# A change to a kernel

A Trainium2 kernel in raw Bass. Each change is traced through the code before it is run; then its result is given, and at the end why.

## The inputs

The reference program's inputs, by name, type and shape:

~~~text
x: float32 [64, 32, 256]
ctx_1024: float32 [64, 257, 128]
mask_BxS2_bf1: bool [64, 257]
L0_xattn_Wq: float32 [256, 2048]
L0_xattn_Wk: float32 [128, 1024]
L0_xattn_Wv: float32 [128, 1024]
L0_xattn_Wo: float32 [2048, 256]
L0_attn_Wqkv_w: float32 [768, 256]
L0_attn_Wqkv_b: float32 [768]
L0_attn_out_w: float32 [256, 256]
L0_attn_out_b: float32 [256]
L0_ffn_router_w: float32 [64, 256]
L0_ffn_w_gate: float32 [64, 256, 96]
L0_ffn_w_up: float32 [64, 256, 96]
L0_ffn_w_down: float32 [64, 96, 256]
L1_xattn_Wq: float32 [256, 2048]
L1_xattn_Wk: float32 [128, 2048]
L1_xattn_Wv: float32 [128, 2048]
L1_xattn_Wo: float32 [2048, 256]
L1_xattn_gq: float32 [128]
L1_xattn_gk: float32 [128]
L1_attn_wq_codes: float32 [256, 2048]
L1_attn_wq_scales: float32 [8, 2048]
L1_attn_bq: float32 [2048]
L1_attn_wk_codes: float32 [256, 2048]
L1_attn_wk_scales: float32 [8, 2048]
L1_attn_bk: float32 [2048]
L1_attn_wv_codes: float32 [256, 2048]
L1_attn_wv_scales: float32 [8, 2048]
L1_attn_bv: float32 [2048]
L1_attn_wo_codes: float32 [2048, 256]
L1_attn_wo_scales: float32 [64, 256]
L1_attn_bo: float32 [256]
L1_ffn_gate_w: float32 [256, 8]
L1_ffn_fc1_w: float32 [8, 256, 256]
L1_ffn_fc1_b: float32 [8, 256]
L1_ffn_fc2_w: float32 [8, 256, 256]
L1_ffn_fc2_b: float32 [8, 256]
L1_ffn_alpha: float32 [8]
~~~

## The kernel

This version passes the check below. Parts that the changes do not touch are left out, as marked.

~~~python
from contextlib import ExitStack
import concourse.bass as bass
from concourse import mybir
ALU = mybir.AluOpType
ACT = mybir.ActivationFunctionType
F32 = mybir.dt.float32
U32 = mybir.dt.uint32
AX_X = mybir.AxisListType.X
P = 128
B, T, D = 64, 32, 256
S2, DC = 257, 128
H, HD = 16, 128
KVH = 8
AH, AD = 16, 16
# ... lines 15 to 18 left out
NC = D // P
NT = B * T // P
BT = P // T
KEYS = B * S2
LN_EPS = 1e-5
SCALE = float(HD) ** -0.5
SLOTS = E0 * CAP
FOLDED = NC * P + D
# ... lines 27 to 41 left out
    def __init__(self, eng, sem, base=0, passed=None):
        self.eng, self.sem, self.base, self.passed, self.n = eng, sem, base, passed, 0
    def __call__(self, ins, alone=False):
# ... lines 45 to 49 left out
def apart(eng, passed):
    eng.sem_inc(passed, 1)
# ... lines 52 to 64 left out
    def take(self):
        if self.stage % 2:
            self.lowest += 1
            return self.lowest - 1
        self.highest -= 1
        return self.highest
# ... lines 71 to 78 left out
    def sb(self, name, shape, dt=F32):
        return self.ctx.enter_context(self.nc.sbuf_tensor(f"{self.name}_{name}", shape, dt))
    def ps(self, name, shape=(P, 512), dt=F32):
        return self.ctx.enter_context(self.nc.psum_tensor(f"{self.name}_{name}_ps", list(shape), dt))
    def sem(self, name):
        if not self.began:
            SIDES.next_stage()
            self.began = True
        return self.ctx.enter_context(self.nc.semaphore(f"{self.name}_{name}", num=SIDES.take()))
# ... lines 88 to 95 left out
        sc = Scope(nc, ctx, "in")
        QUARTERS = 4
        HQ, KVQ = H // QUARTERS, KVH // QUARTERS
        wq, wo = sc.sb("wq", [P, NC, H * HD]), sc.sb("wo", [P, H, D])
        wk, wv = sc.sb("wk", [P, KVH * HD]), sc.sb("wv", [P, KVH * HD])
        wT = sc.sb("wT", [P, 2, 4 * P])
        turned_ps, prod_ps = [sc.ps(f"turned{n}") for n in range(2)], [sc.ps(f"prod{n}") for n in range(2)]
        x_loaded, padded, zeroed, made = sc.sem("x_loaded"), sc.sem("padded"), sc.sem("zeroed"), sc.sem("made")
        loaded = [sc.sem(f"loaded{q}") for q in range(QUARTERS)]
        turned, wT_ready, multiplied, kept = sc.sem("turned"), sc.sem("wT_ready"), sc.sem("multiplied"), sc.sem("kept")
# ... lines 106 to 168 left out
class KeyNorms:
    NQ = H * HD // 512
    HQ = H // NQ
    PAIR = 2
    def __init__(self, sc, ident, ctxT, wk, stats, sums, rk_dram, chunks, banks=NQ, spans=(), groups=()):
        self.ident, self.ctxT, self.wk, self.stats, self.sums, self.rk_dram = ident, ctxT, wk, stats, sums, rk_dram
# ... lines 175 to 210 left out
    def square(self, act, c):
        n = self.rows(c)
        for q in range(1, self.NQ, 2):
            m = self.order[c] * self.NQ + q
            act.wait_ge(self.keyed, m + 1)
            for h in range(self.HQ):
                keys = self.key_ps[m % self.banks][0:n, h * HD:(h + 1) * HD]
                ins = act.activation(keys, keys, ACT.Square, accum_out=self.sums[0:n, c, h * self.NQ + q:h * self.NQ + q + 1])
            ins.then_inc(self.act_took, 1)
    def root(self, act, k, from_act=True):
        a, b = self.spans[k]
        n = self.rows(b - 1)
        act.wait_ge(self.summed, k + 1)
# ... lines 224 to 227 left out
    def keep(self, act, j):
# ... lines 229 to 233 left out
        act.activation(self.rkT[:, j % 2, 0:n], self.rk_ps[0:H, 0:n], ACT.Copy).then_inc(self.rk_kept, 1)
# ... lines 235 to 242 left out
    def begin_dve(self, dve):
        dve.memset(self.eps[:, :], LN_EPS).then_inc(self.eps_set, 1)
    def add_up(self, dve, k, first=None, from_dve=True):
# ... lines 246 to 252 left out
        if k:
            dve.wait_ge(self.summed, k)
# ... lines 255 to 260 left out
        ins.then_inc(self.summed, 1)
# ... lines 262 to 286 left out
def cross_attention(nc, I, layer, x_sb, ident, ctxT, folded, spare, rk_dram, last_cols, pairs, slots_all=None,
                    weights_all=None, slot_out=None, after=None, head=None, slot_rows=None, held=None):
    with ExitStack() as ctx:
        sc = Scope(nc, ctx, f"xa{layer}")
        G = 2
        NB = G * BT
        R = H * T // P
        HR = H // R
        ST = NB * R
        ITERS = NT // G
        N = G * P
        HP = H // 2
        RING, SCALES = (8, 4) if layer else (4, 2)
        ROWS = 8
        CTX_AHEAD = 4
        EARLY, EXP_AHEAD = 2, 4
        SR, AHEAD, ROWS_AT_ONCE = (10, 6, 2) if layer else (8, 4, 1)
# ... lines 304 to 308 left out
        PRE = (SCALES - 1) * R
        assert S2 == KB * P + 1 and 2 * KB == R and R <= AHEAD <= 2 * R and SR % ROWS_AT_ONCE == 0
        NQ = H * HD // 512
        wq = spare[:, :].rearrange("p (c n) -> p c n", c=NC) if layer else None
        head = head or first_rows(sc)
        stats, mv, rstd, xn = (head[n] for n in ("stats", "mv", "rstd", "xn"))
        minus_half, xnT = sc.sb("minus_half", [P, G * H]), sc.sb("xnT", [P, NC, N])
        qT = sc.sb("qT", [P, NB, H, T]) if layer else spare[:, :].rearrange("p (b h t) -> p b h t", b=NB, h=H)
# ... lines 317 to 327 left out
        if layer == 0:
            mask = sc.sb("mask", [P, B, S2], mybir.dt.uint8)
            mask_rows, any_row = sc.sb("mask_rows", [B, S2], mybir.dt.uint8), sc.sb("any_row", [B, 1])
            any_diag, ones, any_key = sc.sb("any_diag", [B, B]), sc.sb("ones", [B, P]), sc.sb("any_key", [P, B])
            valid, bias = sc.sb("valid", [P, S2]), sc.sb("bias", [P, 2, S2])
            last_key = sc.sb("last_key", [P, ROWS, DC])
# ... lines 334 to 341 stand in the diff
            got = next_rows(ctxT)
# ... lines 343 to 345 left out
        misc_ps = [sc.ps(f"misc{n}") for n in range(2)]
        score_ps = [sc.ps(f"score{n}") for n in range(2)]
        probsT_ps = [sc.ps(f"probsT{n}") for n in range(2)]
# ... lines 349 to 352 left out
        last_ready, rows_loaded, ones_set = sc.sem("last_ready"), sc.sem("rows_loaded"), sc.sem("ones_set")
        passed, act_passed, pool_passed = sc.sem("passed"), sc.sem("act_passed"), sc.sem("pool_passed")
# ... lines 355 to 360 left out
        dve_chain, pool_chain = sc.sem("dve_chain"), sc.sem("pool_chain")
# ... lines 362 to 368 stand in the diff
        probs_ready, turned, turned_kept = sc.sem("probs_ready"), sc.sem("turned"), sc.sem("turned_kept")
# ... lines 370 to 374 left out
        def _(sp):
            sc.clear_next(sp)
            if layer == 0:
# ... lines 378 to 417 left out
                sp.wait_ge(cleared, 16 * (ITERS * CLEARS + 1))
# ... lines 419 to 422 left out
            def items(i, codes=False):
                for b in range(NB):
# ... lines 425 to 428 left out
                    sp.wait_ge(weighed, item * R)
                    for j in range(HR):
                        src = rk_dram[bass.ds(item, 1), :, j * R:(j + 1) * R, :].rearrange("a c r s -> (a c) (r s)")
                        sp.dma_start(key_scale[j * T:(j + 1) * T, b % SCALES, :, :].rearrange("p r s -> p (r s)"),
                                     src.unsqueeze(1).broadcast_to([RK_COPIES, T // RK_COPIES, R * S2])
                                     ).then_inc(kscale_loaded[b % SCALES], 16)
                    if codes and b in (1, 3):
                        after.load_codes(sp, ("wq", "wk")[b // 2], i, codes_ahead)
            for g in range(SA_GROUPS):
# ... lines 438 to 444 stand in the diff
            sp.wait_ge(weighed, ITERS * ST + PRE)
            for g in range(SA_GROUPS):
                after.load_codes(sp, "wv", g, codes_ahead)
# ... lines 448 to 450 left out
        def _(pe):
            def turn_x(g):
                pe.wait_ge(normed, g * G + G)
                if not isinstance(g, int) or g > 0:
                    pe.wait_ge(added, (g - 1) * G)
                for t in range(G):
                    for c in range(NC):
# ... lines 458 to 470 stand in the diff
                pe.wait_ge(added, i * G)
                pe.wait_ge(ctx_kept, i * NB + b)
                for k in range(KB):
# ... lines 474 to 483 stand in the diff
                    for c in range(NC):
                        ins = pe.matmul(misc_ps[hp % 2][:, j * N:(j + 1) * N], folded[:, 2 * hp + j, c * P:(c + 1) * P],
                                        xnT[:, c, :], start=(c == 0), stop=(c == NC - 1))
                ins.then_inc(q_made, 1)
            def score(i, s):
                b, r = s // R, s % R
                pe.wait_ge(weighed, i * ST + (s - 1 + PRE))
# ... lines 491 to 497 left out
            def turn(i, s):
                pe.wait_ge(probs_ready, i * ST + s + 1)
                pe.wait_ge(turned_kept, i * ST + max(s - 1, 0))
                for k in range(KB):
                    ins = pe.transpose(probsT_ps[s % 2][:, k * P:(k + 1) * P], probs[:, s % SR, k * P:(k + 1) * P], ident[:, :])
                ins.then_inc(turned, 1)
            def mix(i, m):
                b, half, k = m // (2 * KB), m // KB % 2, m % KB
                if k == 0:
                    pe.wait_ge(turned_kept, i * ST + (b * R + (half + 1) * (R // 2)))
# ... lines 508 to 516 left out
            def project(i, t, heads):
                if heads.start == 0:
                    pe.wait_ge(mix_kept, i * NB + (t + 1) * BT)
                for h in heads:
                    ins = pe.matmul(misc_ps[t][:, 0:D], mixT[:, h, t * P:(t + 1) * P], folded[:, h, NC * P:FOLDED],
                                    start=(h == 0), stop=(h == H - 1))
# ... lines 523 to 531 stand in the diff
                        score(i, s + AHEAD)
                    if s >= LAG:
                        mix(i, s - LAG)
                    if layer == 0 and s % R == 2 and not (last and s // R + CTX_AHEAD >= NB):
                        turn_ctx(i, s // R + CTX_AHEAD)
                    if s == ST - 3 and not last:
                        turn_x(i + 1)
                rest = list(range(ST - LAG, ST))
                if last:
                    for m in rest:
                        mix(i, m)
                    for t in range(G):
# ... lines 544 to 556 stand in the diff
                    score(i + 1, s)
                    if s == 1:
                        project(i, 0, range(H // 2, H))
                    if s == R - 1 and AHEAD > R:
                        project(i, 1, range(H // 2))
                project(i, 1, range(H // 2 if AHEAD > R else 0, H))
            pe.sem_inc(mixed, RING)
# ... lines 564 to 573 stand in the diff
                    pe.wait_ge(keys_loaded[b], 32)
                    for k in range(KB):
# ... lines 576 to 578 left out
            if layer == 0:
                pe.wait_ge(any_ready, 2)
                pe.wait_ge(ones_set, 1)
                pe.matmul(misc_ps[1][:, 0:B], ones[:, :], any_diag[:, :], start=True, stop=True).then_inc(any_spread, 1)
# ... lines 583 to 589 left out
            iteration(ITERS - 1, True)
        @block.scalar
        def _(act):
            def keep_xnT(g):
# ... lines 594 to 607 stand in the diff
                               misc_ps[0][:, :].rearrange("p (h b t) -> p h b t", h=2, t=T), ACT.Copy
                               ).then_inc(q_kept_act, 1)
            def exp(i, s):
                b, col = s // R, slice(s % SR, s % SR + 1)
                if layer == 0:
                    act.wait_ge(weighed, i * ST + s + 1 + PRE)
# ... lines 614 to 620 stand in the diff
                b, r = s // R, s % R
                if r == 0:
                    act.wait_ge(mixed, i * NB + max(b - 1, 0) + RING)
                act.wait_ge(turned, i * ST + s + 1)
                act.activation(probsT[:, b % 2, :, r * P:(r + 1) * P],
                               probsT_ps[s % 2][:, 0:KB * P].rearrange("p (k n) -> p k n", k=KB), ACT.Copy
                               ).then_inc(turned_kept, 1)
# ... lines 628 to 636 left out
            def iteration(i, last):
                for s in range(ST):
# ... lines 639 to 641 left out
                    if s >= 2 * R and s % R == 0:
                        keep_mix(i, s // R - 2)
                    if s == ST - 3 and not last:
                        keep_xnT(i + 1)
                keep_mix(i, NB - 2)
# ... lines 647 to 669 stand in the diff
                act.wait_ge(last_ready, 1)
            with act.Fori(0, ITERS - 1) as i:
                iteration(i, False)
            iteration(ITERS - 1, True)
        @block.vector
        def _(dve):
            FIRST = 1 + EXP_AHEAD // ROWS_AT_ONCE
            LINKS = 1 + ST // ROWS_AT_ONCE
            TAKES = G * K0 // (HP // 2)
# ... lines 679 to 685 left out
            def normalize(g):
                dve.wait_ge(rstd_ready, g + 1)
                dve.wait_ge(x_turned, g)
# ... lines 689 to 702 stand in the diff
                if layer == 0:
                    if r == 0:
                        dve.wait_ge(bias_ready, i * NB + b + 1)
# ... lines 706 to 712 stand in the diff
                dve.wait_ge(turned, i * ST + max(s - SR + 1, 0))
                dve.wait_ge(scored, i * ST + s + 1)
                apart(dve, passed)
                dve.tensor_tensor_reduce(out=probs[:, s % SR, :], in0=score_ps[s % 2][:, 0:S2], in1=other, scale=1.0,
                                         scalar=start, op0=op, op1=pick, accum_out=top[:, col]).then_inc(weighed, 1)
            def shift_rows(i, first):
                b, r, cols = first // R, first % R, slice(first % SR, first % SR + ROWS_AT_ONCE)
# ... lines 720 to 726 stand in the diff
                    weigh(i, s)
                if layer == 1:
                    shift_rows(i, first)
            def share_out(i, first, link):
                dve.wait_ge(exped, i * ST + (first + ROWS_AT_ONCE))
# ... lines 732 to 736 left out
            def add(i, t):
                dve.wait_ge(projected, i * G + t + 1)
                tile = x_sb[:, bass.ds(i * G + t, 1), :].rearrange("p a d -> p (a d)")
                dve.tensor_tensor(tile, tile, misc_ps[t][:, 0:D], ALU.add).then_inc(added, 1)
            def take(j, n):
                t, k = n % G, n // G
                tile = x_sb[:, bass.ds((j + 1) * G + t, 1), :].rearrange("p a d -> p (a d)")
                if n == 0:
                    dve.wait_ge(gathered, j * (16 * G * K0) + 16 * K0)
                if k:
                    dve.wait_ge(taken[t], j * K0 + k)
                dve.scalar_tensor_tensor(out=tile, in0=got[:, t, k, :], scalar=weights_all[:, bass.ds(((j + 1) * G + t) * K0 + k, 1)],
                                         in1=tile, op0=ALU.mult, op1=ALU.add).then_inc(taken[t], 1)
# ... lines 750 to 784 left out
            dve.sem_inc(weighed, PRE)
# ... lines 786 to 801 left out
            if layer == 0:
                dve.wait_ge(last_turned, 1)
                dve.tensor_copy(last_cols[:, :], score_ps[0][:, 0:B])
                dve.tensor_copy(every_last, score_ps[0][:, 0:B]).then_inc(last_kept, 1)
# ... lines 806 to 810 left out
                dve.tensor_copy(any_key[:, :], misc_ps[1][:, 0:B]).then_inc(any_ready, 1)
# ... lines 812 to 818 left out
            assert link.n == FIRST, link.n
            with dve.Fori(0, ITERS - 2 if layer else ITERS - 1) as i:
                iteration(i, False, layer == 1)
            if layer == 1:
                iteration(ITERS - 2, False, False)
# ... lines 824 to 831 stand in the diff
                link(pool.tensor_scalar(rstd[:, :], mv[:, :, 1], LN_EPS, None, ALU.add))
                pool.tensor_tensor(rstd[:, :], rstd[:, :], minus_half[:, 0:G], ALU.pow).then_inc(rstd_ready, 1)
            def mask_bias(i, b, link):
                pool.wait_ge(bias_ready, i * NB + b)
                pool.wait_ge(weighed, (i * NB + b) * R)
                apart(pool, pool_passed)
                link(pool.tensor_copy(valid[:, :], mask[:, bass.ds(i * NB + b, 1), :].rearrange("p a s -> p (a s)")),
                     alone=True)
                pool.tensor_scalar(bias[:, b % 2, :], valid[:, :], 1.0, -1e30, ALU.subtract, ALU.mult
                                   ).then_inc(bias_ready, 1)
            def less_last(i, b):
# ... lines 843 to 845 left out
                apart(pool, pool_passed)
# ... lines 847 to 866 stand in the diff
                for b in range(NB):
# ... lines 868 to 900 left out
            pool.memset(minus_half[:, :], -0.5).then_inc(begun, 1)
            pool.wait_ge(begun, 1)
            link = Chain(pool, pool_chain, 0, pool_passed)
            if layer == 0:
                norm_scale(0, link)
            else:
                pool.sem_inc(rstd_ready, 1)
# ... lines 908 to 913 stand in the diff
            if layer == 0:
                for n in range(RING):
                    pool.sem_inc(keys_stored[n], 16)
                pool.memset(ones[:, :], 1.0).then_inc(ones_set, 1)
# ... lines 918 to 926 left out
            if layer == 1:
                pool.wait_ge(gathered, (ITERS - 2) * (16 * G * K0) + 16 * K0)
def next_rows(ctxT):
    return ctxT[:, 2 * SA_WEIGHT:2 * SA_WEIGHT + 2 * K0 * D].rearrange("p (g k d) -> p g k d", g=2, k=K0)
def key_scales(ctxT):
    R = H * T // P
# ... lines 933 to 941 left out
def self_attention(nc, I, x_sb, ident, folded, wk_next, router):
    with ExitStack() as ctx:
        sc = Scope(nc, ctx, "sa0")
        HC = AH // NC
        w_rows, out_rows = held_weights(wk_next)
        wT, outT = sc.sb("wT", [P, NC, 3 * D]), sc.sb("outT", [P, NC, D])
        bias_qkv, bias_out = sc.sb("bias_qkv", [P, 3 * NC]), sc.sb("bias_out", [P, D])
        head_mask = sc.sb("head_mask", [P, HC])
        stats, mv, rstd, minus_half = sc.sb("stats", [P, 6]), sc.sb("mv", [P, 2]), sc.sb("rstd", [P, 1]), sc.sb("minus_half", [P, 1])
        xn, xnT = sc.sb("xn", [P, D]), sc.sb("xnT", [P, 2, NC, P])
# ... lines 952 to 955 left out
        flips = sc.sb("flips", [P, 2, AH, T])
        mix_rows, mixT = sc.sb("mix_rows", [P, D]), sc.sb("mixT", [P, NC, P])
        score_ps = [sc.ps(f"score{n}", [P, AH, T]) for n in range(2)]
# ... lines 959 to 968 left out
        rows_ready, mix_turned = sc.sem("rows_ready"), sc.sem("mix_turned")
# ... lines 970 to 974 left out
        def behind(n):
            return not isinstance(n, int) or n >= 0
# ... lines 977 to 996 left out
        def _(pe):
# ... lines 998 to 1026 left out
            def mix(n, odd):
                pe.wait_ge(flipped, n + 1)
                pe.wait_ge(v_kept, n + 1)
                pe.wait_ge(rows_ready, n)
# ... lines 1031 to 1038 left out
            def turn_mix(n):
                pe.wait_ge(rows_ready, n + 1)
# ... lines 1041 to 1240 left out
def route(nc, I, x_sb, ident, router, slots_all, weights_all, slot_rows, norms_of, w_in, w_out, next_loads):
    with ExitStack() as ctx:
        sc = Scope(nc, ctx, "rt")
        RING = 4
        routerT = sc.sb("routerT", [P, NC, E0])
        upto, ones, slot_base = sc.sb("upto", [P, P]), sc.sb("ones", [P, P]), sc.sb("slot_base", [P, E0])
        stats, mv, rstd, minus_half = sc.sb("stats", [P, 2, 6]), sc.sb("mv", [P, 2, 2]), sc.sb("rstd", [P, 2]), sc.sb("minus_half", [P, 1])
        xn, xnT = sc.sb("xn", [P, RING, D]), sc.sb("xnT", [P, NC, P])
        prob, rest, chosen, before = (sc.sb(n, [P, E0]) for n in ("prob", "rest", "chosen", "before"))
        gate, code, picked = sc.sb("gate", [P, E0]), sc.sb("code", [P, E0]), sc.sb("picked", [P, K0, E0])
        top, best, scale = sc.sb("top", [P, 1]), sc.sb("best", [P, K0]), sc.sb("scale", [P, 4])
# ... lines 1252 to 1462 left out
        both, u = slice(2 * t, 2 * t + 2), t % EXPERT_RING
# ... lines 1464 to 1469 left out
def experts(nc, I, ident, slot_rows, slot_out, norms_of, w_in, w_out, part_in):
    with ExitStack() as ctx:
        sc = Scope(nc, ctx, "ex")
# ... lines 1473 to 1490 left out
        turned, rowsT_ready, mid_made, gated, hidden_ready = (sc.sem(n) for n in (
            "turned", "rowsT_ready", "mid_made", "gated", "hidden_ready"))
# ... lines 1493 to 1518 left out
        def _(pe):
            def turn(t):
# ... lines 1521 to 1527 left out
                ins.then_inc(turned, 1)
            def middle(t):
# ... lines 1530 to 1534 left out
                for e in range(PAIR):
                    own = slice(e * CAP, (e + 1) * CAP)
# ... lines 1537 to 1545 left out
            def finish(t):
# ... lines 1547 to 1549 left out
                for e in range(PAIR):
                    own = slice(e * CAP, (e + 1) * CAP)
# ... lines 1552 to 1571 left out
        def _(act):
            def keep_rowsT(t):
                if t > 1:
                    act.wait_ge(mid_made, t - 1)
                act.wait_ge(turned, t + 1)
# ... lines 1577 to 1653 left out
def first_rows(sc, xn=None):
    G = 2
    return dict(stats=sc.sb("stats", [P, G, 6]), mv=sc.sb("mv", [P, G, 2]), rstd=sc.sb("rstd", [P, G]),
                xn=sc.sb("xn", [P, G, D]) if xn is None else xn)
def bridge(nc, I, x_sb, ident, ctxT, slots_all, weights_all, slot_out, wk, wv, wo, gains, norms_of, folded, wq, head):
    with ExitStack() as ctx:
        sc = Scope(nc, ctx, "br")
        G = 2
        LAST = ALL_CHUNKS - 1
        spans = [(ROOTED, BRIDGE), (BRIDGE, LAST), (LAST, ALL_CHUNKS)]
        groups = [(a, a + 4) for a in range(ROOTED, LAST, 4)] + [(LAST, ALL_CHUNKS)]
# ... lines 1665 to 1671 stand in the diff
        gathered = [sc.pool_dma_sem(f"gathered{u}") for u in range(G + 1)]
# ... lines 1673 to 1691 left out
        def _(pe):
            def turn_head(h):
# ... lines 1694 to 1711 stand in the diff
                for c in CHUNKS.get(h, ()):
                    norms.keys(pe, c)
# ... lines 1714 to 1717 left out
                    norms.turn(pe, j)
        @block.scalar
# ... lines 1720 to 1726 stand in the diff
                for c in CHUNKS.get(h, ()):
                    norms.square(act, c)
# ... lines 1729 to 1735 left out
        def _(dve):
            norms.begin_dve(dve)
            norms.add_up(dve, 0, first=ROUTE_CHUNKS, from_dve=False)
# ... lines 1739 to 1750 stand in the diff
                else:
# ... lines 1752 to 1782 left out
        def _(pool):
# ... lines 1784 to 1793 left out
            pool.tensor_scalar(head["rstd"][:, :], head["mv"][:, :, 1], LN_EPS, None, ALU.add).then_inc(eased, 1)
            pool.wait_ge(eased, 1)
            pool.tensor_tensor(head["rstd"][:, :], head["rstd"][:, :], half[:, :], ALU.pow).then_inc(rstd_ready, 1)
            pool.wait_ge(gathered[G], 16 * K0)
def routed_experts(nc, I, x_sb, ident, ctxT, rk_dram, folded, spare, wk, router, slot_rows, slot_out, slots_all, weights_all, head):
    with ExitStack() as ctx:
        sc = Scope(nc, ctx, "moe")
        wq = spare[:, :].rearrange("p (c n) -> p c n", c=NC)
        stats, sums = sc.sb("kn_stats", [P, ROUTE_CHUNKS, 2, 2, 6]), sc.sb("kn_sums", [P, ALL_CHUNKS, H])
        wv, wo, gains = sc.sb("wv1", [P, H * HD]), sc.sb("wo1", [P, H, D]), sc.sb("gains", [P, 2])
# ... lines 1804 to 1809 left out
        def next_loads(eng, loaded):
            eng.dma_start(gains[:, 0:1], I["L1_xattn_gq"].rearrange("(d a) -> d a", a=1)).then_inc(loaded, 16)
            eng.dma_start(gains[:, 1:2], I["L1_xattn_gk"].rearrange("(d a) -> d a", a=1)).then_inc(loaded, 16)
            eng.dma_start(wq[:, :, :], I["L1_xattn_Wq"].rearrange("(c p) n -> p c n", p=P)).then_inc(loaded, 16)
            eng.dma_start(wv[:, :], I["L1_xattn_Wv"]).then_inc(loaded, 16)
            eng.dma_start(wo[:, :, :], I["L1_xattn_Wo"].rearrange("(h d) n -> d h n", d=HD)).then_inc(loaded, 16)
# ... lines 1816 to 1824 left out
class fp4_weights:
    def __init__(self, I, big, spare):
        self.I = I
        self.wq, self.wk, self.wo, self.wv = (big[:, n * SA_WEIGHT:(n + 1) * SA_WEIGHT] for n in range(4))
        self.scales = spare[:, :].rearrange("p (m c n) -> p m c n", m=SCALE_SLOTS, c=NC)
        self.pieces = [(n, g) for g in range(SA_GROUPS) for n in ("wq", "wk")] + [(n, g) for n in ("wv", "wo") for g in range(SA_GROUPS)]
    def whole(self, name):
        flat = {"wq": self.wq, "wk": self.wk, "wv": self.wv, "wo": self.wo}[name]
# ... lines 1833 to 1854 left out
def self_attention_fp4(nc, I, x_sb, ident, weights, ahead, w, q, expert_rows, expert_ids):
    with ExitStack() as ctx:
        sc = Scope(nc, ctx, "sa1")
        G = 4
        NG = H // G
        wq, wk, wv, wo = (weights.whole(n) for n in ("wq", "wk", "wv", "wo"))
        bias_q, bias_k, bias_v = (sc.sb(n, [P, H]) for n in ("bias_q", "bias_k", "bias_v"))
        bias_out = sc.sb("bias_out", [P, D])
        stats, mv, rstd, minus_half = sc.sb("stats", [P, 6]), sc.sb("mv", [P, 2]), sc.sb("rstd", [P, 1]), sc.sb("minus_half", [P, 1])
        xn, xnT = sc.sb("xn", [P, D]), sc.sb("xnT", [P, NC, P])
        qT, kT, v = sc.sb("qT", [P, H, P]), sc.sb("kT", [P, H, P]), sc.sb("v", [P, H * HD])
        blocks, top, total = sc.sb("blocks", [P, H, T]), sc.sb("top", [P, H]), sc.sb("total", [P, H])
        probsT, mixT = sc.sb("probsT", [P, H, P]), sc.sb("mixT", [P, H, P])
        score_ps = sc.ps("score", [P, H, T])
# ... lines 1869 to 1876 left out
        q_made, q_kept, k_made, k_kept, v_made, v_kept = (sc.sem(n) for n in (
# ... lines 1878 to 1882 left out
        upto, ones = sc.sb("upto", [P, P]), sc.sb("ones", [P, P])
        expert_base, block_start, tile_number = sc.sb("expert_base", [P, E1]), sc.sb("block_start", [P, RT]), sc.sb("tile_number", [P, TILES])
        prob, others, chosen, before, gate, code, picked = (sc.sb("r_" + n, [P, E1]) for n in (
            "prob", "others", "chosen", "before", "gate", "code", "picked"))
# ... lines 1887 to 2093 left out
        def _(dve):
            PLAIN_LINKS, LINKS = 6, 16
# ... lines 2096 to 2312 left out
def last_experts(nc, I, x_sb, ident, out, w, q, expert_rows, expert_ids, expert_out):
    with ExitStack() as ctx:
        sc = Scope(nc, ctx, "ff1")
        FC = F1 // P
        KEPT = 3
        GT = DENSE
# ... lines 2319 to 2323 left out
        minus_half = sc.sb("minus_half", [P, GT])
        stats, mv, rstd = sc.sb("stats", [P, GT, 6]), sc.sb("mv", [P, GT, 2]), sc.sb("rstd", [P, GT])
        xn, xnT = sc.sb("xn", [P, GT, D]), sc.sb("xnT", [P, NC, GT, P])
# ... lines 2327 to 2343 left out
        weighed, weight_turned, weightT_ready, biased, based = (sc.sem(n) for n in (
            "weighed", "weight_turned", "weightT_ready", "biased", "based"))
# ... lines 2346 to 2659 left out
        sc = Scope(nc, ctx, "all")
        x_sb, ident = sc.sb("x", [P, NT + 2, D]), sc.sb("ident", [P, P])
# ... lines 2662 to 2670 left out
            ctxT, folded = big, sc.sb("folded", [P, H, FOLDED])
# ... lines 2672 to 2720 left out
~~~

## The check

Each version is built for the chip and then run in the instruction-level simulator with its race detector on. The run must end, and the outputs must be finite and agree with the reference within bounds. A version can fail by a data race, a semaphore race, a deadlock, NaN or inf, wrong values, a read of memory that it has not written, or a refusal by the build. The simulator fills memory that was never written with NaN and refuses most reads of bytes that still belong to an earlier tile.

## Change 1, to the kernel above

~~~diff
--- before.py
+++ after.py
@@ -334,8 +334,9 @@
             rows, last_rows = held[:, :].rearrange("p (n k d) -> p n k d", n=ROWS, k=KB), sc.sb("last_rows", [B, DC])
             cleared, next_loaded = sc.sem("cleared"), sc.sem("next_loaded")
         else:
-            q_sum, q_rms = sc.sb("q_sum", [P, G, H]), sc.sb("q_rms", [P, G, H])
-            row_scale = sc.sb("row_scale", [P, G, BT, R])
+            plain, squares = sc.sb("plain", [P, 2, 2, N]), folded[:, :, P:2 * P]
+            flips, ones = sc.sb("flips", [P, 2, NB, T]), sc.sb("ones", [P, T])
+            row_scale = sc.sb("row_scale", [P, NB, R])
             key_scale = key_scales(ctxT)
             shift = sc.sb("shift", [P, SR])
             places = sc.sb("places", [P, G, K0], U32)
@@ -362,7 +363,8 @@
         var_ready, rstd_ready, normed = sc.sem("var_ready"), sc.sem("rstd_ready"), sc.sem("normed")
         x_turned, xnT_ready = sc.sem("x_turned"), sc.sem("xnT_ready")
         q_made, q_kept_act, q_kept_dve = sc.sem("q_made"), sc.sem("q_kept_act"), sc.sem("q_kept_dve")
-        n_made, n_squared, rows_ready = sc.sem("n_made"), sc.sem("n_squared"), sc.sem("rows_ready")
+        plain_made, plain_kept, plain_squared, q_kept = (sc.sem(n) for n in ("plain_made", "plain_kept", "plain_squared", "q_kept"))
+        summed, sums_flipped, rows_ready = sc.sem("summed"), sc.sem("sums_flipped"), sc.sem("rows_ready")
         bias_ready = sc.sem("bias_ready")
         scored, exped = sc.sem("scored"), sc.sem("exped")
         weighed, shifted = sc.sem("weighed"), sc.sem("shifted")
@@ -438,7 +440,7 @@
                 items(g, codes=True)
             with sp.Fori(SA_GROUPS, ITERS - 1) as i:
                 items(i)
-            sp.wait_ge(n_made, ITERS * (G * NQ))
+            sp.wait_ge(plain_made, ITERS * HP)
             for m in range(SCALE_SLOTS):
                 after.load_scales(sp, m, scales_ahead)
             items(ITERS - 1)
@@ -458,13 +460,42 @@
                         ins = pe.transpose(misc_ps[0][:, c * N + t * P:c * N + (t + 1) * P],
                                            xn[:, t, c * P:(c + 1) * P], ident[:, :])
                 ins.then_inc(x_turned, 1)
-            def query_norms(g):
-                for m in range(G * NQ):
-                    pe.wait_ge(n_squared, g * (G * NQ) + max(m - 1, 0))
+            def plain_queries(g, hp):
+                if hp >= 2:
+                    pe.wait_ge(plain_kept, g * HP + hp - 1)
+                    pe.wait_ge(plain_squared, g * HP + hp - 1)
+                for j in range(2):
+                    h = 2 * hp + j
                     for c in range(NC):
-                        ins = pe.matmul(misc_ps[m % 2][:, :], xnT[:, c, (m // NQ) * P:(m // NQ + 1) * P],
-                                        wq[:, c, (m % NQ) * 512:(m % NQ + 1) * 512], start=(c == 0), stop=(c == NC - 1))
-                    ins.then_inc(n_made, 1)
+                        ins = pe.matmul(misc_ps[hp % 2][:, j * N:(j + 1) * N], wq[:, c, h * HD:(h + 1) * HD], xnT[:, c, :],
+                                        start=(c == 0), stop=(c == NC - 1))
+                ins.then_inc(plain_made, 1)
+            def turn_queries(g, hp):
+                pe.wait_ge(plain_kept, g * HP + hp + 1)
+                if hp >= 2:
+                    pe.wait_ge(q_kept, g * HP + hp - 1)
+                else:
+                    pe.wait_ge(weighed, g * ST + PRE)
+                for j in range(2):
+                    ins = pe.matmul(score_ps[hp % 2][:, j * N:(j + 1) * N], folded[:, 2 * hp + j, 0:P], plain[:, hp % 2, j, :],
+                                    start=True, stop=True)
+                ins.then_inc(q_made, 1)
+            def sum_squares(g, r):
+                pe.wait_ge(plain_squared, g * HP + 2 * r + 2)
+                if r < 2:
+                    pe.wait_ge(turned_kept, g * ST)
+                for j in range(HR):
+                    pe.matmul(probsT_ps[r % 2][j * T:(j + 1) * T, r // 2 * N:(r // 2 + 1) * N], ones[:, :], squares[:, r % 2 * H // 2 + 2 * j:r % 2 * H // 2 + 2 * j + 2, :],
+                              start=True, stop=True).then_inc(summed, 1)
+            def all_queries(g, behind):
+                plain_queries(g, 0)
+                for hp in range(HP):
+                    if hp + 1 < HP:
+                        plain_queries(g, hp + 1)
+                    turn_queries(g, hp)
+                    if hp % 2:
+                        sum_squares(g, hp // 2)
+                    behind(hp)
             def turn_ctx(i, b):
                 at, half = b % ROWS, b % 2
                 pe.wait_ge(keys_loaded[at], (i * (NB // ROWS) + b // ROWS) * 32 + 32)
@@ -474,10 +505,8 @@
                     ins = pe.transpose(misc_ps[1][:, (half * KB + k) * P:(half * KB + k + 1) * P], rows[:, at, k, :], ident[:, :])
                 ins.then_inc(ctx_turned, 1)
             def queries(g, hp):
-                if layer == 0 and hp == 1 and not isinstance(g, int):
+                if hp == 1 and not isinstance(g, int):
                     pe.wait_ge(ctx_kept, g * NB + CTX_AHEAD)
-                if layer == 1 and hp < 2:
-                    pe.wait_ge(n_squared, g * (G * NQ) + G * NQ - 1 + hp)
                 if hp >= 2:
                     pe.wait_ge(q_kept_dve if hp % 2 else q_kept_act, g * (HP // 2) + hp // 2)
                 for j in range(2):
@@ -523,9 +552,14 @@
                 if heads.stop == H:
                     ins.then_inc(projected, 1)
             def queries_kept(g):
+                if layer == 1:
+                    pe.wait_ge(q_kept, g * HP + HP)
+                    return
                 pe.wait_ge(q_kept_act, g * (HP // 2) + HP // 2)
                 pe.wait_ge(q_kept_dve, g * (HP // 2) + HP // 2)
             def iteration(i, last):
+                if layer == 1:
+                    pe.wait_ge(sums_flipped, i * R + R)
                 for s in range(ST):
                     turn(i, s)
                     if s + AHEAD < ST:
@@ -544,13 +578,16 @@
                         project(i, t, range(H))
                     return
                 pe.wait_ge(xnT_ready, i + 2)
-                if layer == 1:
-                    query_norms(i + 1)
-                for hp in range(HP):
-                    queries(i + 1, hp)
+                def mix_rest(hp):
                     if 1 <= hp <= LAG:
                         mix(i, rest[hp - 1])
-                pe.wait_ge(q_kept_act, (i + 1) * (HP // 2) + HP // 2)
+                if layer == 1:
+                    all_queries(i + 1, mix_rest)
+                else:
+                    for hp in range(HP):
+                        queries(i + 1, hp)
+                        mix_rest(hp)
+                    pe.wait_ge(q_kept_act, (i + 1) * (HP // 2) + HP // 2)
                 project(i, 0, range(H // 2))
                 queries_kept(i + 1)
                 for s in range(AHEAD):
@@ -564,10 +601,11 @@
             turn_x(0)
             pe.wait_ge(xnT_ready, 1)
             if layer == 1:
-                query_norms(0)
-            for hp in range(HP):
-                queries(0, hp)
-            if layer == 0:
+                pe.wait_ge(ones_set, 1)
+                all_queries(0, lambda hp: None)
+            else:
+                for hp in range(HP):
+                    queries(0, hp)
                 pe.wait_ge(last_loaded, 16)
                 pe.transpose(score_ps[0][:, 0:B], last_rows[:, :], ident[0:B, 0:B]).then_inc(last_turned, 1)
                 for b in range(CTX_AHEAD):
@@ -594,14 +632,25 @@
                 act.wait_ge(x_turned, g + 1)
                 act.activation(xnT[:, :, :], misc_ps[0][:, :].rearrange("p (c n) -> p c n", c=NC), ACT.Copy
                                ).then_inc(xnT_ready, 1)
-            def square_queries(g):
-                act.wait_ge(rows_ready, g)
-                for m in range(G * NQ):
-                    act.wait_ge(n_made, g * (G * NQ) + m + 1)
-                    for j in range(H // NQ):
-                        own, h = misc_ps[m % 2][:, j * HD:(j + 1) * HD], m % NQ * (H // NQ) + j
-                        ins = act.activation(own, own, ACT.Square, accum_out=q_sum[:, m // NQ, h:h + 1])
-                    ins.then_inc(n_squared, 1)
+            def square(g, hp):
+                r = hp // 2
+                act.wait_ge(plain_made, g * HP + hp + 1)
+                if not isinstance(g, int) or r >= 2:
+                    act.wait_ge(summed, HR * (g * R + r - 1))
+                at = r % 2 * H // 2 + hp % 2 * 4
+                act.activation(squares[:, at:at + 4, :], misc_ps[hp % 2][:, :].rearrange("p (a n) -> p a n", n=P),
+                               ACT.Square).then_inc(plain_squared, 1)
+            def keep_turned_queries(g, hp):
+                act.wait_ge(q_made, g * HP + hp + 1)
+                act.activation(qT[:, :, 2 * hp:2 * hp + 2, :].rearrange("p b h t -> p h b t"),
+                               score_ps[hp % 2][:, :].rearrange("p (h b t) -> p h b t", h=2, t=T), ACT.Copy).then_inc(q_kept, 1)
+            def all_queries(g, behind):
+                square(g, 0)
+                for hp in range(HP):
+                    if hp + 1 < HP:
+                        square(g, hp + 1)
+                    keep_turned_queries(g, hp)
+                    behind(hp)
             def keep_queries(g, hp):
                 act.wait_ge(q_made, g * HP + hp + 1)
                 act.activation(qT[:, :, 2 * hp:2 * hp + 2, :].rearrange("p b h t -> p h b t"),
@@ -614,7 +663,7 @@
                     scale, least = -1.0, top[:, col]
                 else:
                     act.wait_ge(shifted, i * (ST // ROWS_AT_ONCE) + s // ROWS_AT_ONCE + 1)
-                    scale, least = row_scale[:, b // BT, b % BT, s % R:s % R + 1], shift[:, col]
+                    scale, least = row_scale[:, b, s % R:s % R + 1], shift[:, col]
                 act.activation(probs[:, s % SR, :], probs[:, s % SR, :], ACT.Exp, bias=least,
                                scale=scale, accum_out=total[:, col]).then_inc(exped, 1)
             def keep_turned(i, s):
@@ -647,23 +696,25 @@
                 if last:
                     keep_mix(i, NB - 1)
                     return
-                if layer == 1:
-                    square_queries(i + 1)
-                for hp in range(0, HP, 2):
-                    keep_queries(i + 1, hp)
+                def last_mix(hp):
                     if hp == 4:
                         keep_mix(i, NB - 1)
                 if layer == 1:
-                    act.wait_ge(rows_ready, i + 2)
+                    all_queries(i + 1, last_mix)
+                    act.wait_ge(rows_ready, (i + 2) * R)
+                else:
+                    for hp in range(0, HP, 2):
+                        keep_queries(i + 1, hp)
+                        last_mix(hp)
                 for s in range(EXP_AHEAD):
                     exp(i + 1, s)
             keep_xnT(0)
             if layer == 1:
-                square_queries(0)
-            for hp in range(0, HP, 2):
-                keep_queries(0, hp)
-            if layer == 1:
-                act.wait_ge(rows_ready, 1)
+                all_queries(0, lambda hp: None)
+                act.wait_ge(rows_ready, R)
+            else:
+                for hp in range(0, HP, 2):
+                    keep_queries(0, hp)
             for s in range(EXP_AHEAD):
                 exp(0, s)
             if layer == 0:
@@ -689,14 +740,32 @@
                 for t in range(G):
                     dve.tensor_scalar(xn[:, t, :], x_sb[:, bass.ds(g * G + t, 1), :], mv[:, t, 0:1], rstd[:, t:t + 1],
                                       ALU.subtract, ALU.mult).then_inc(normed, 1)
+            def keep_plain(g, hp):
+                dve.wait_ge(plain_made, g * HP + hp + 1)
+                if not isinstance(g, int) or hp >= 2:
+                    dve.wait_ge(q_made, g * HP + hp - 1)
+                dve.tensor_copy(plain[:, hp % 2, :, :], misc_ps[hp % 2][:, :].rearrange("p (j n) -> p j n", j=2)).then_inc(plain_kept, 1)
+            def flip_sums(g, r):
+                dve.wait_ge(summed, HR * (g * R + r + 1))
+                if not isinstance(g, int) or r >= 2:
+                    dve.wait_ge(rows_ready, g * R + r - 1)
+                dve.transpose(flips[:, r % 2, :, :], probsT_ps[r % 2][:, r // 2 * N:(r // 2 + 1) * N].rearrange("p (b t) -> p b t", t=T)
+                              ).then_inc(sums_flipped, 1)
             def keep_queries(g, more=False):
+                if layer == 1:
+                    for hp in range(HP):
+                        keep_plain(g, hp)
+                        if hp % 2 and hp > 1:
+                            flip_sums(g, hp // 2 - 1)
+                        if more:
+                            for n in range(hp * TAKES // 2, (hp + 1) * TAKES // 2):
+                                take(g, n)
+                    flip_sums(g, R - 1)
+                    return
                 for hp in range(1, HP, 2):
                     dve.wait_ge(q_made, g * HP + hp + 1)
                     dve.tensor_copy(qT[:, :, 2 * hp:2 * hp + 2, :].rearrange("p b h t -> p h b t"),
                                     misc_ps[1][:, :].rearrange("p (h b t) -> p h b t", h=2, t=T)).then_inc(q_kept_dve, 1)
-                    if more:
-                        for n in range(hp // 2 * TAKES, (hp // 2 + 1) * TAKES):
-                            take(g, n)
             def weigh(i, s):
                 b, r = s // R, s % R
                 col = slice(s % SR, s % SR + 1)
@@ -706,7 +775,7 @@
                     other, op, pick, start = bias[:, b % 2, :], ALU.add, ALU.min, 3.4e38
                 else:
                     if s == 0:
-                        dve.wait_ge(rows_ready, i + 1)
+                        dve.wait_ge(rows_ready, i * R + R)
                     if r == 0:
                         dve.wait_ge(kscale_loaded[b % SCALES], i * (16 * HR * NB // SCALES) + 16 * HR * (b // SCALES + 1))
                     other, op, pick, start = key_scale[:, b % SCALES, r, :], ALU.mult, ALU.max, -3.4e38
@@ -720,7 +789,7 @@
                 dve.wait_ge(weighed, i * ST + (first + ROWS_AT_ONCE + PRE))
                 apart(dve, passed)
                 dve.scalar_tensor_tensor(out=shift[:, cols], in0=top[:, cols], scalar=-1.0,
-                                         in1=row_scale[:, b // BT, b % BT, r:r + ROWS_AT_ONCE], op0=ALU.mult, op1=ALU.mult
+                                         in1=row_scale[:, b, r:r + ROWS_AT_ONCE], op0=ALU.mult, op1=ALU.mult
                                          ).then_inc(shifted, 1)
             def weigh_rows(i, first):
                 for s in range(first, first + ROWS_AT_ONCE):
@@ -824,8 +893,8 @@
             iteration(ITERS - 1, True, False)
         @block.gpsimd
         def _(pool):
-            LINKS = 1 + NB if layer == 0 else 1 + 2
-            FIRST = 1 if layer == 0 else 1 + 2
+            LINKS = 1 + NB if layer == 0 else 1 + R
+            FIRST = 1 if layer == 0 else 1 + R
             def norm_scale(g, link):
                 pool.wait_ge(var_ready, g + 1)
                 apart(pool, pool_passed)
@@ -847,20 +916,12 @@
                 pool.tensor_tensor(keys[:, b % RING], rows[:, b % ROWS], last_key[:, b % ROWS, :].unsqueeze(1).broadcast_to([P, KB, DC]), ALU.subtract
                                    ).then_inc(keys_ready, 1)
             def row_scales(g, link):
-                flat = q_rms[:, :, :].rearrange("p g h -> p (g h)")
-                pool.wait_ge(n_squared, g * (G * NQ) + G * NQ)
-                apart(pool, pool_passed)
-                link(pool.tensor_scalar(flat, q_sum[:, :, :].rearrange("p g h -> p (g h)"), 1.0 / HD, LN_EPS,
-                                        ALU.mult, ALU.add))
-                link(pool.tensor_tensor(flat, flat, minus_half[:, :], ALU.pow), alone=True)
-                for b in range(BT):
-                    for j in range(HR):
-                        ins = pool.tensor_scalar(
-                            row_scale[j * T:(j + 1) * T, :, b, :],
-                            q_rms[b * T:(b + 1) * T, :, :].rearrange("p g (r j) -> p g r j", j=HR)[:, :, :, j],
-                            SCALE, None, ALU.mult)
-                ins.then_inc(rows_ready, 1)
-                pool.wait_ge(rows_ready, g + 1)
+                for r in range(R):
+                    pool.wait_ge(sums_flipped, g * R + r + 1)
+                    apart(pool, pool_passed)
+                    link(pool.tensor_scalar(row_scale[:, :, r], flips[:, r % 2, :, 0], LN_EPS * HD, None, ALU.add))
+                    pool.tensor_tensor(row_scale[:, :, r], row_scale[:, :, r], minus_half[:, 0:NB], ALU.pow).then_inc(rows_ready, 1)
+                pool.wait_ge(rows_ready, (g + 1) * R)
                 apart(pool, pool_passed)
             def iteration(i, last, more):
                 link = Chain(pool, pool_chain, i * LINKS + FIRST, pool_passed)
@@ -908,6 +969,7 @@
                 pool.sem_inc(pool_chain, 1)
                 link.n = 1
             if layer == 1:
+                pool.memset(ones[:, :], 1.0).then_inc(ones_set, 1)
                 next_places(1)
                 gather(range(K0, G * K0))
                 pool.wait_ge(gathered, 16 * K0)
@@ -1665,7 +1727,7 @@
         EARLY = (BRIDGE - ROOTED) // 4
         got = sc.sb("got", [P, G, K0, D])
         norms = norms_of(sc, range(BRIDGE, ALL_CHUNKS), banks=4, spans=spans, groups=groups)
-        wT, gain = sc.sb("wT", [P, 2, 4 * P]), sc.sb("gain", [P, 1])
+        wvT, gain = sc.sb("wvT", [P, 2, P]), sc.sb("gain", [P, 1])
         turned_ps, prod_ps = [sc.ps(f"turned{n}") for n in range(2)], sc.ps("prod")
         gain_ready, turned, wT_ready, multiplied, folded_kept = (sc.sem(n) for n in (
             "gain_ready", "turned", "wT_ready", "multiplied", "folded_kept"))
@@ -1694,18 +1756,13 @@
                 at, ps = slice(h * HD, (h + 1) * HD), turned_ps[h % 2]
                 if h > 1:
                     pe.wait_ge(wT_ready, h - 1)
-                for c in range(NC):
-                    pe.transpose(ps[:, c * P:(c + 1) * P], wq[:, c, at], ident[:, :])
-                pe.transpose(ps[:, 2 * P:3 * P], wk[:, at], ident[:, :])
-                pe.transpose(ps[:, 3 * P:4 * P], wv[:, at], ident[:, :]).then_inc(turned, 1)
+                pe.transpose(ps[:, 0:P], wk[:, at], ident[:, :])
+                pe.transpose(ps[:, P:2 * P], wv[:, at], ident[:, :]).then_inc(turned, 1)
             def fold_head(h):
-                w = wT[:, h % 2]
                 pe.wait_ge(wT_ready, h + 1)
                 if h:
                     pe.wait_ge(folded_kept, h)
-                for c in range(NC):
-                    pe.matmul(prod_ps[:, c * P:(c + 1) * P], w[:, c * P:(c + 1) * P], w[:, 2 * P:3 * P], start=True, stop=True)
-                pe.matmul(prod_ps[:, 2 * P:2 * P + D], w[:, 3 * P:4 * P], wo[:, h, :], start=True, stop=True).then_inc(multiplied, 1)
+                pe.matmul(prod_ps[:, 0:D], wvT[:, h % 2], wo[:, h, :], start=True, stop=True).then_inc(multiplied, 1)
             turn_head(0)
             turn_head(1)
             for h in range(H):
@@ -1720,7 +1777,7 @@
         def _(act):
             def keep_folded(h):
                 act.wait_ge(multiplied, h + 1)
-                act.activation(folded[:, h, :], prod_ps[:, 0:FOLDED], ACT.Copy).then_inc(folded_kept, 1)
+                act.activation(folded[:, h, NC * P:FOLDED], prod_ps[:, 0:D], ACT.Copy).then_inc(folded_kept, 1)
             act.wait_ge(norms.eps_set, 1)
             norms.root(act, 0, from_act=False)
             for h in range(H):
@@ -1739,12 +1796,12 @@
             dve.tensor_tensor(gain[:, :], gains[:, 0:1], gains[:, 1:2], ALU.mult).then_inc(gain_ready, 1)
             dve.wait_ge(gain_ready, 1)
             def keep_turned(h):
-                w, ps = wT[:, h % 2], turned_ps[h % 2]
+                ps = turned_ps[h % 2]
                 dve.wait_ge(turned, h + 1)
                 if h > 1:
                     dve.wait_ge(multiplied, h - 1)
-                dve.tensor_scalar(w[:, 0:2 * P], ps[:, 0:2 * P], gain[:, 0:1], None, ALU.mult)
-                dve.tensor_copy(w[:, 2 * P:4 * P], ps[:, 2 * P:4 * P]).then_inc(wT_ready, 1)
+                dve.tensor_scalar(folded[:, h, 0:P], ps[:, 0:P], gain[:, 0:1], None, ALU.mult)
+                dve.tensor_copy(wvT[:, h % 2], ps[:, P:2 * P]).then_inc(wT_ready, 1)
             def add(k, t):
                 if k == 0:
                     dve.wait_ge(gathered[t], 16 * K0)
~~~

### Trace

1. Hunks in order.
- Layer-1 buffers: `q_sum`, `q_rms` go. New are `plain` [P,2,2,N], `squares` = `folded[:, :, P:2*P]`, `flips` [P,2,NB,T], `ones` [P,T], `row_scale` [P,NB,R].
- Semaphores: `n_made`, `n_squared` go; `plain_made`, `plain_kept`, `plain_squared`, `q_kept`, `summed`, `sums_flipped` come.
- SP waits on `plain_made` before `load_scales`.
- PE: `plain_queries` writes `misc_ps`, `turn_queries` writes `score_ps`, `sum_squares` writes `probsT_ps`.
- `queries` becomes layer 0 only; `queries_kept`, `iteration` and the prologue get layer-1 waits.
- ACT: `square` reads `misc_ps` and writes `squares`; `keep_turned_queries` reads `score_ps` and writes `qT`; new `rows_ready` counts and `row_scale` index.
- DVE: `keep_plain` reads `misc_ps`; `flip_sums` reads `probsT_ps`; `take` is redistributed.
- Pool: `LINKS`, `FIRST`, `row_scales`, the `ones` memset.
- `bridge`: `wvT` replaces `wT`; `folded[:, h, 0:P]` takes gain times wk transposed; `keep_folded` writes only `NC*P:FOLDED`.

2. Constants. NC=2, NT=16, BT=4, G=2, NB=8, R=16·32/128=4, HR=4, ST=32, ITERS=8, N=256, HP=8, PRE=(4−1)·4=12 in layer 1, FOLDED=512. Each `misc_ps`, `score_ps`, `probsT_ps` is [128,512] fp32, which is 2 KiB a partition, one whole bank.

3. Who touches `misc_ps[hp % 2]` after the plain matmuls?
- PE: `ins.then_inc(plain_made, 1)` on the last matmul of `plain_queries(g, hp)`.
- ACT `square`: `act.wait_ge(plain_made, g * HP + hp + 1)`, then `summed` only when g is not an int or r ≥ 2, then `act.activation(squares[...], misc_ps[hp % 2][:, :]..., ACT.Square)`.
- DVE `keep_plain`: `dve.wait_ge(plain_made, g * HP + hp + 1)`, then `q_made` only when g is not an int or hp ≥ 2, then `dve.tensor_copy(plain[...], misc_ps[hp % 2][:, :]...)`.

For g=0, hp=0: both engines wait for `plain_made` ≥ 1 and nothing more among the printed lines. Both read all 512 columns on all 128 partitions of `misc_ps[0]`. Does a chain through another engine order them? `plain_kept` is waited on only by PE, and so is `plain_squared`. ACT's earlier instruction is `keep_xnT(0)`, which depends on `x_turned`, not on `keep_plain`. At hp=1 the same holds on `misc_ps[1]` with `plain_made` ≥ 2.

At hp=2: `keep_plain` adds `q_made` ≥ 1, which follows `plain_kept` ≥ 1 through `turn_queries(0,0)`. `square(0,2)` comes after `keep_turned_queries(0,0)`, which waits `q_made` ≥ 1 too. Both are again released by `plain_made` ≥ 3, with neither waiting on the other. The last trip, hp=7, has ACT waiting `summed` ≥ 8 and DVE `q_made` ≥ 6; both are PE signals issued before `plain_queries(0,7)`.

The Trainium skill, page "PSUM — Partial Sum Buffer", states that any two different engines on one bank and quadrant at once raise a collision error, a ScalarE read against a VectorE read included, and that colliding readers get wrong data. The layer-0 code keeps the two apart: ACT's `keep_queries` reads `misc_ps[0]` and DVE's reads `misc_ps[1]`. The new pair shares a bank with no order, from the first trip of layer 1: a PSUM bank conflict. The DVE prologue that calls `keep_queries(0)` is left out.

4. Do `sum_squares` writes meet `flip_sums` reads in `probsT_ps`? r=0 writes bank 0 columns 0:256, r=1 bank 1 columns 0:256, r=2 bank 0 columns 256:512, r=3 bank 1 columns 256:512. `sum_squares(g,2)` waits `plain_squared` ≥ 6 only; it has no wait on `sums_flipped`. In PE order it follows `plain_queries(g,6)` and `turn_queries(g,5)`, whose wait is `plain_kept` ≥ g·8+6. DVE order is `keep_plain(3)`, `flip_sums(0)`, `keep_plain(4)`, `keep_plain(5)`, with `take` calls between them where `more` is true, so that count is posted by a later instruction on DVE's in-order queue, behind `flip_sums(0)`. Likewise `sum_squares(g,3)` follows `turn_queries(g,7)` with `plain_kept` ≥ 8, behind `flip_sums(1)`. The order rests on the queue, not on a completion signal of the flip itself; at most a second, later conflict.

5. Operands of `sum_squares`. `ones` is [128,32], so M=32, and the output sits at partitions 32j. The moving operand is two rows of `squares`, 128 wide with step 512, 256 elements in all, matching N=256 output columns. `square` writes at = r%2·8 + hp%2·4, four rows: index a = 2·j' + token half. For r=0, hp=0 gives rows 0..3 (heads 0, 1) and hp=1 rows 4..7 (heads 2, 3). `sum_squares` j reads rows 2j, 2j+1, head 4r+j. This agrees with the old `(r j)` head split. Each j writes its own quadrant with `start=True`, and per the same PSUM page the cleared region is bank by written quadrant, bits only, so columns 0:256 keep their data.

6. Reuse of `squares`. `square(g,4)` has r=2 and overwrites rows 0..3; it waits `summed` ≥ 4·(4g+1), the four matmuls of r=0. For r=0 of g=1 the wait is 4·3=12, covering r=2 of g=0. `folded[:, :, 128:256]` is no longer written by `bridge` and is read in layer 1 only as `squares`, after `square` wrote it.

7. Deadlock? PE: plain(0), plain(1), turn(0), plain(2), turn(1), sum(0). `plain_queries(2)` needs `plain_kept` ≥ 1 and `plain_squared` ≥ 1, both reachable. `keep_plain(2)` needs `q_made` ≥ 1 from turn(0), issued before plain(2). `flip_sums(0)` after `keep_plain(3)` needs `summed` ≥ 4, from sum(0), which needs `plain_squared` ≥ 2. `turn_queries(0,0)` waits `weighed` ≥ 12, supplied by `dve.sem_inc(weighed, PRE)`; its place against the prologue's `keep_queries(0)` is partly in omitted lines. `flip_sums(g,2)` waits `rows_ready` ≥ 4g+1, posted by Pool after flip 0. No cycle appears among the printed waits.

8. `score_ps` sharing. `turn_queries(i+1, 0)` waits `weighed` ≥ (i+1)·32+12, all 32 weighs of iteration i. hp ≥ 2 waits `q_kept` ≥ g·8+hp−1, the ACT copy of hp−2 in that bank. `queries_kept` waits `q_kept` ≥ g·8+8 before `score`. `iteration` waits `sums_flipped` ≥ 4i+4 before `turn` writes `probsT_ps`, and `sum_squares` r<2 waits `turned_kept` ≥ 32g. These hold.

9. Arithmetic. The 32×32 DVE transpose of a block with equal rows puts token t's sum on partition 32j+t, and column 0 is read. (sum + eps·128)^−0.5 equals SCALE·(sum/128 + eps)^−0.5. `minus_half` has 32 columns, 8 are used. `row_scales` makes one `link` per r, 4 in all, matching 1+R. `take`: with TAKES = 2·K0/4, eight slices of `hp * TAKES // 2` cover 0..4·TAKES as before.

10. `bridge`. `folded[:, h, 0:P]` holds wk transposed, [d, dc], scaled per partition d by `gain`; `turn_queries` contracts it over d with `plain`, which gives the former folded product. `wT_ready` rides on the second DVE instruction, and `wvT[:, h % 2]` is guarded by `multiplied` ≥ h−1. Semaphore count grows by four; the limit in `SIDES` is left out. SBUF grows by about 4 KiB for `plain` and 2 KiB for `flips`, and the total cannot be formed.

11. Weighing. The unordered ACT and DVE reads of `misc_ps[0]` in step 3 have no semaphore between them on any schedule and come at g=0, hp=0 of layer 1, ahead of the weaker case in step 4. Counts and values otherwise close. A refusal for space or for the partition-96 matmul output stays possible but is not shown by printed lines. The forecast is a PSUM bank conflict reported as a data race.

Verdict before the run: it fails with a data race (chance of passing: 22 in 100).

### Result

The version failed with a data race.

~~~text
PsumBankConflict: PSUM bank conflict (core 0): Activation READ(xa1_misc0_ps) and the earlier DVE READ(xa1_misc0_ps) both use PSUM bank 0, partitions 0-31, and nothing orders them: the earlier instruction is DVE instruction #2568 and engine Activation is only synchronized with DVE instructions through #2567.
Prior Instruction I-13867 : DVE TensorCopy wait:S[xa1_plain_made]>=1 out=[dt.float32@xa1_plain_set:[[1024, 128], [1, 512]]] in=[dt.float32@xa1_misc0_ps_set:[[512, 128], [1, 512]]]  update:S[xa1_plain_kept]++1
Current Instruction I-13242 : ACT Activation wait:S[xa1_plain_made]>=1 out=[dt.float32@cross_folded_set+128:[[8192, 128], [512, 4], [1, 128]]] in=[dt.float32@xa1_misc0_ps_set:[[512, 128], [1, 512]], 0, 1, 0] func=ActivationFunctionType.Square  update:S[xa1_plain_squared]++1
~~~

## Trying a fix

Step 3 found this fault. The message's DVE #2568 is `keep_plain(0, 0)` and its Activation is `square(0, 0)`, both released by `xa1_plain_made` at 1 on bank 0. A repair must order every such pair or keep its two reads off one bank; waiting for `plain_kept` in `square` also keeps the matmul order, since that copy itself follows `plain_made`.

~~~diff
--- before.py
+++ after.py
@@ -635,5 +635,5 @@
             def square(g, hp):
                 r = hp // 2
-                act.wait_ge(plain_made, g * HP + hp + 1)
+                act.wait_ge(plain_kept, g * HP + hp + 1)
                 if not isinstance(g, int) or r >= 2:
                     act.wait_ge(summed, HR * (g * R + r - 1))
~~~

Each `square` now starts after the DVE copy of the same bank, and `plain_queries` already waits for both readers before it writes there again. The new edge makes no cycle: `keep_plain(hp)` needs `q_made` from turn hp−2, which needs `q_kept` from the copy of hp−4, earlier on ACT. The count is the one PE uses. The remaining risk is a second fault behind the first, such as the flips in `probsT_ps`, or an order in left-out lines. Chance of passing: 77 in 100.

The patched version passed the check.

The pass confirms that ACT's read now follows DVE's copy; the patched version was not run on a chip. The patch cures the fault. It gives up the overlap of the two reads, and it also puts each `square` behind what DVE's queue holds before that `keep_plain`, such as the `take` calls where `more` is true. "`plain_queries` already waits for both readers" holds only under `if hp >= 2:`; for hp 0 and 1 of a later g, `turn_queries(g, 7)` and `sum_squares(g, 3)` of the previous g have waited for both counts to reach `g * HP + 8`.

## Why change 1 failed

The rule stands in the Trainium skill, page "PSUM — Partial Sum Buffer": two engines may not use one bank and quadrant at once, even when both only read. Before the change, ACT alone read the norm products in `misc_ps`, and the kept queries were split, ACT on `misc_ps[0]` and DVE on `misc_ps[1]`. By that page a chip would be harmed where the reads overlap: a collision error, and mostly wrong data for the readers (not run on a chip).

The trace in hindsight. Step 3 decided it, with the right pair, bank and trip.

Step 4's weaker doubt, `sum_squares(g, 2)` writing `probsT_ps[0]` with no wait on `sums_flipped`, concerns lines that the patched version keeps. The checker accepted that order there, which settles nothing about the chip.

Steps 3 and 7 rested on the left-out DVE prologue, and step 10 on the left-out semaphore limit and space total. The failing run had already reached layer 1, so the build accepted the space, the semaphores and the partition-96 matmul output that step 11 left open.

To carry over. When a change gives one PSUM matmul result two readers on different engines, check that a wait, direct or through another engine, puts one after the other's completion, or that one reads an SBUF copy. A shared wait on the matmul's semaphore leaves them unordered, and two reads of one bank and quadrant collide when they overlap in time, at different columns too; the same holds where one or both accesses are writes.
